# Macaron layer: top-2 expert feed-forward, time-mixing attention, top-2 expert feed-forward

A Trainium2 kernel in raw Bass, and a series of changes to it. Each change is traced through the code, then its result is given.

The kernel sends tokens through top-2 experts, a time-mixing attention block and the experts again, in seven runs that together make 177 tiles of 128 rows. The pool queue scatters rows to DRAM by expert, the sync queue loads them into `rin`, the tensor engine turns them and multiplies by expert weights into `pa`, `pb` and `py`, the scalar engine applies Silu and copies `py` to `yrow`, and the vector engine forms `h`. `down` runs `SKEW` = 3 tiles behind the up-projections, and each row of `yrow` is stored, and the tokens' rows are later gathered back. Normalisation, routing and attention steps are placed before and between the tiles by `make_plan`. The pool queue walks `TRANSFERS`, the other engines walk the same `PLAN`, and semaphores whose targets are tile numbers or counts over `PLAN` order the engines.

## The inputs

The reference program's inputs, by name, type and shape:

~~~text
L0_attn_x: float32 [8, 512, 128]
L0_attn_time_mix_k: float32 [1, 1, 128]
L0_attn_time_mix_v: float32 [1, 1, 128]
L0_attn_time_mix_r: float32 [1, 1, 128]
L0_attn_time_decay: float32 [128]
L0_attn_time_first: float32 [128]
L0_attn_Wk: float32 [128, 128]
L0_attn_Wv: float32 [128, 128]
L0_attn_Wr: float32 [128, 128]
L0_attn_Wo: float32 [128, 128]
L0_ffn_gate_w: float32 [128, 8]
L0_ffn_w1: float32 [8, 128, 512]
L0_ffn_w3: float32 [8, 128, 512]
L0_ffn_w2: float32 [8, 512, 128]
~~~

## The kernel

This version passes the check below. Parts that the changes do not touch are left out, as marked.

~~~python
from collections import Counter, namedtuple
from contextlib import ExitStack
import concourse.bass as bass
from concourse import mybir
ALU = mybir.AluOpType
ACT = mybir.ActivationFunctionType
AX = mybir.AxisListType
F32 = mybir.dt.float32
F16 = mybir.dt.float16
BF16 = mybir.dt.bfloat16
I32 = mybir.dt.int32
U8 = mybir.dt.uint8
P = 128
B, S, D = 8, 512, 128
E, F, TOPK = 8, 512, 2
FC = F // P
JU = S // P
FIRST = (2, 2, 2, 2)
SECOND = (3, 3, 2)
UNITS = FIRST + SECOND
R1 = len(FIRST)
RUNS = len(UNITS)
SET = tuple(r % R1 for r in range(RUNS))
SETS = max(SET) + 1
U0 = tuple(sum(UNITS[r // R1 * R1:r]) for r in range(RUNS))
UG = max(UNITS)
JG = UG * JU
T = 128
STEPS = tuple((u * S * TOPK + E * (T - 1)) // T for u in UNITS)
SINGLES = E + 1
PAIRS = tuple((n - SINGLES) // 2 for n in STEPS)
NQ = tuple(n + SINGLES for n in PAIRS)
ROWS = tuple(max(STEPS[g::R1]) * T for g in range(SETS))
START = tuple(sum(STEPS[:r]) for r in range(RUNS + 1))
QSTART = tuple(sum(NQ[:r]) for r in range(RUNS + 1))
TILES = START[RUNS]
assert all(n == 2 * p + SINGLES for n, p in zip(STEPS, PAIRS)) and len(SECOND) <= R1
UPW, DNW = 4 * F // 2, FC * D
WORDS = UPW + DNW
EPS = 1e-5
WS = 64.0
MAGIC = 0x5F3759DF
NEG = -1e30
BIG = 3e38
STEEP = 60.0
XSLOTS = 3
SLOTS = 3
YSLOTS = 4
RING = 6
SKEW = 3
NORM = ("stats", "rsqrt", "norm", "hi", "lo", "turn", "xnT", "logits", "keep")
MIX = ("combine", "mstats", "mrsqrt", "mnorm", "hi_m", "lo_m", "turn_m", "xT", "pk", "k", "pv", "v", "peak", "pr", "r",
       "gaps", "exps", "sum_a", "sum_b", "weigh", "divide", "divide2", "att", "out", "add")
CHOOSE = ("pick", "pick2", "count", "place", "place2", "scatter", "tiles", "weights")
FINISH = ("combine", "write")
MIX_DONE = MIX.index("att") + 1
NEEDS = {"turn": ("norm",), "pv": ("xT",), "pr": ("xT",), "peak": ("k",), "gaps": ("peak",), "sum_a": ("exps", "v"),
         "sum_b": ("exps",), "divide": ("weigh", "r"), "scatter": ("place2",), "tiles": ("place2",),
         "weights": ("pick2",)}
HOLDS = [("turn", "A", "xnT"), ("turn_m", "A", "xT"), ("pv", "A", "v"), ("out", "A", "add"), ("count", "A", "place2"),
         ("logits", "B", "keep"), ("pk", "B", "k"), ("pr", "B", "r"), ("count", "B", "place"),
         ("xnT", "xnT", "keep"), ("pick", "routing", "weights"), ("peak", "gaps", "exps"), ("exps", "exps", "weigh"),
         ("sum_a", "sums", "att")]
WORK = {"dve": {"combine": 2.6, "stats": 1.3, "mstats": 1.3, "rsqrt": 2.2, "mrsqrt": 2.2, "lo": 0.7, "lo_m": 0.7,
                "peak": 2.0, "gaps": 1.4, "sum_a": 1.9, "sum_b": 1.9, "weigh": 1.4, "divide": 1.6, "divide2": 1.8,
                "att": 1.6, "add": 0.7, "pick": 1.7, "pick2": 1.8, "place": 2.3, "place2": 2.0, "tiles": 0.9,
                "weights": 0.2},
        "act": {"norm": 1.7, "mnorm": 1.7, "hi": 0.6, "hi_m": 0.6, "xnT": 0.6, "keep": 0.2, "xT": 1.0, "k": 0.6,
                "v": 0.6, "r": 0.6, "exps": 4.3},
        "pe": {"turn": 0.45, "logits": 0.9, "turn_m": 0.85, "pk": 1.3, "pv": 1.3, "pr": 1.3, "count": 0.9, "out": 0.9},
        "sp": {"write": 0.0, "scatter": 0.0}}
ENGINE = {step: eng for eng in WORK for step in WORK[eng]}
UP, TURN, DOWN, COPY_T, COPY_Y, SILU, H = 0.67, 0.055, 0.92, 0.3, 0.28, 0.6, 0.69
HOP, LAND, SEND, LOAD = 0.1, 2.6, 1.1, 2.3
SLIP = {"dve": 6.5, "act": 2.6, "pe": 2.0}
SPACE = 1.5
EARLY = -1
LEAD = 2
def tile_of(t):
    run = max(r for r in range(RUNS) if START[r] <= t)
    i = t - START[run]
    if i < 2 * PAIRS[run]:
        return QSTART[run] + i // 2, i % 2, 2
    return QSTART[run] + i - PAIRS[run], 0, 1
TILE_OF = [tile_of(t) for t in range(TILES)]
FIRST_STEP = [next(t for t in range(TILES) if TILE_OF[t][0] == q) for q in range(QSTART[RUNS])]
def last_step(q):
    return FIRST_STEP[q] + TILE_OF[FIRST_STEP[q]][2] - 1
class Chain:
    def __init__(self, steps, run, unit, due, start, follows=()):
        self.steps, self.run, self.unit, self.due, self.start = steps, run, unit, due, start
        self.follows, self.ends = list(follows), {}
    def next(self):
        return self.steps[len(self.ends)] if len(self.ends) < len(self.steps) else None
    def end(self):
        return self.ends.get(self.steps[-1])
class Clock:
    def __init__(self):
        self.free = dict.fromkeys(("pe", "act", "dve", "sp", "pool"), 0.0)
        self.h, self.y, self.rT, self.turned = {}, {}, {}, {}
        self.rows = {0: 0.0}
        self.turn(0, 0.0)
    def turn(self, q, at):
        run, n = max(r for r in range(RUNS) if QSTART[r] <= q), TILE_OF[FIRST_STEP[q]][2]
        at = max(at, self.rows[run], self.rT.get(q - 1, 0.0))
        at += 2 * n * TURN
        self.free["act"] = self.rT[q] = max(self.free["act"], at + HOP) + n * COPY_T
        return at
    def tile(self, t):
        q, half, _ = TILE_OF[t]
        up1 = max(self.free["pe"], self.rT[q] + HOP, self.h.get(t - 2, 0.0) + HOP) + UP
        if t > SKEW:
            self.free["act"] = self.y[t - SKEW - 1] = max(self.free["act"], self.down + HOP) + COPY_Y
        turned = self.turn(q + 1, up1) if t + 1 < TILES and TILE_OF[t + 1][1] == 0 else up1
        up3 = turned + UP
        silu = max(self.free["act"], up1 + HOP) + SILU
        self.h[t] = self.free["dve"] = max(self.free["dve"], silu + HOP, up3 + HOP) + H
        self.free["act"], self.free["pe"] = silu, up3
        if t >= SKEW:
            self.free["pe"] = self.down = max(up3, self.y.get(t - SKEW - 1, 0.0) + HOP) + DOWN
def make_plan():
    chains, mixed, gathered = [], {}, {}
    def chain(*args):
        chains.append(Chain(*args))
        return chains[-1]
    def route(run, normed):
        chain(CHOOSE, run, 0, (START[run], 0), 0.0, normed)
    never = 1e9
    route(1, [])
    for run in range(2, R1):
        route(run, [chain(NORM, run, b, (START[run], 1), 0.0) for b in range(UNITS[run])])
    for g in range(R1):
        for b in range(UNITS[g]):
            u = U0[g] + b
            need = next(r for r in range(R1, RUNS) if U0[r] <= u < U0[r] + UNITS[r])
            mixed[u] = gathered[g, b] = chain(MIX, g, b, (START[need], 2 + u), never)
        for run in range(R1, RUNS):
            if U0[run] + UNITS[run] in range(U0[g] + 1, U0[g] + UNITS[g] + 1):
                route(run, [chain(NORM, run, b, (START[run], 1), 0.0, [mixed[U0[run] + b]])
                            for b in range(UNITS[run])])
    for run in range(R1, RUNS - 1):
        for b in range(UNITS[run]):
            gathered[run, b] = chain(FINISH, run, b, (START[min(run + 2, RUNS - 1)], 3), never)
    plan, first, one = [], range(UNITS[0]), range(UNITS[1])
    def soon(run, *steps):
        plan.extend((EARLY, step, run, b) for step, b in steps)
    soon(0, *(("stats", b) for b in first), ("rsqrt", 0), ("split", 0))
    soon(0, *((step, b) for b in first for step in ("norm", "turn")[:2 - min(b, 1)]))
    soon(0, ("xnT", 0), ("hi", 0), ("lo", 0), ("split", 1))
    for b in first:
        soon(0, *((step, b + 1) for step in ("turn", "hi", "lo") if b + 1 in first), ("logits", b), ("keep", b))
        soon(0, *((step, b + 1) for step in ("xnT",) if b + 1 in first))
    soon(0, ("split", 2), *((step, 0) for step in CHOOSE))
    soon(1, *(("stats", b) for b in one), ("rsqrt", 0))
    soon(0, ("split", 3), ("split", 4))
    soon(1, *((step, b) for b in one for step in ("norm", "turn", "xnT", "hi", "lo", "logits", "keep")))
    soon(0, *(("split", e) for e in range(5, E)))
    clock, transfers, waiting = Clock(), [], []
    free, held, freed = clock.free, {}, {}
    normed = []
    left = {run: UNITS[run] * JU * TOPK for run in range(1, RUNS)}
    def ready(c):
        step, ends = c.next(), c.ends
        lane = [other for other in chains[:chains.index(c)] if other.steps is c.steps]
        if step is None or c.start == never or any(len(other.ends) <= len(ends) for other in lane):
            return None
        times = [c.start] + [ends[need] for need in NEEDS.get(step, c.steps[max(len(ends) - 1, 0):len(ends)])
                             if need in ends]
        if not ends:
            times += [other.end() for other in c.follows]
        if step == "xT":
            times += [other.ends.get("att") for other in lane[:-1]]
        if step == "keep":
            times += [other.ends.get("pick2") for other in chains if other.steps is CHOOSE and other.run < c.run]
        if step in ("norm", "mnorm") and len(normed) >= XSLOTS:
            old = normed[-XSLOTS]
# ... lines 177 to 198 left out
    def ask(at, due, name, run, units):
        waiting.append([due, at, name, run, [(b, j, c) for b in units for j in range(JU) for c in range(TOPK)]])
    def send(tile, until):
        while True:
            now = [w for w in waiting if w[1] <= until and not (w[2] == "gather" and any(
                c.next() == "combine" for c in chains if c.unit == w[4][0][0] and gathered.get((c.run, c.unit)) is c
                and c.run < w[3]))]
# ... lines 206 to 215 left out
            if not many:
                waiting.remove(first)
                if name == "gather":
                    gathered[run, transfers[-1][3]].start = free["pool"] + LAND
# ... lines 220 to 236 left out
    for tile in range(TILES):
        clock.tile(tile)
# ... lines 239 to 259 left out
PLAN, TRANSFERS, _ = make_plan()
def count(steps, upto):
    order = [p[1:] for p in PLAN if p[1] in steps]
    return order.index(upto) + 1
def run_of(t):
    return max(r for r in range(RUNS) if START[r] <= t)
def wait(eng, sem, value):
    if not isinstance(value, int) or value > 0:
        eng.wait_ge(sem, value)
def in_order(tile, step, before_tiles=None):
    for _, name, run, b in (p for p in PLAN if p[0] == EARLY):
        step(name, run, b)
    if before_tiles:
        before_tiles()
    for t in range(TILES):
        tile(t)
        for _, name, run, b in (p for p in PLAN if p[0] == t):
            step(name, run, b)
def last_steps(step):
    for _, name, run, b in (p for p in PLAN if p[0] == TILES):
        step(name, run, b)
def macaron_kernel(nc, x, channel_vecs, att_w, gate, w1, w3, w2, out):
    with ExitStack() as ctx:
        def sb(name, shape, dt=F32):
            return ctx.enter_context(nc.sbuf_tensor(name, shape, dt))
        def ps(name, shape, dt=F32):
            return ctx.enter_context(nc.psum_tensor(name, shape, dt))
        def sem(name):
            return ctx.enter_context(nc.semaphore(name))
        rows_in = [nc.dram_tensor(f"rows_in{g}", (ROWS[g], 2 * D), F16, kind="Internal").ap() for g in range(SETS)]
        rows_out = [nc.dram_tensor(f"rows_out{g}", (ROWS[g], D), F32, kind="Internal").ap() for g in range(SETS)]
# ... lines 291 to 340 left out
        sil = sb("sil", [P, 2, FC * T])
        h = sb("h", [P, RING, FC * T])
        yrow = sb("yrow", [P, YSLOTS, D])
        yg = sb("yg", [P, UG, TOPK, JU, D])
        xT = sb("xT", [P, 2, 2, S + 2], F16)
        kk = sb("kk", [P, 2, S])
        vv = sb("vv", [P, 2, S])
        tr = sb("tr", [P, 2, S])
        stage_w = shared[:].rearrange("p (a k f) -> p a k f", a=2, k=E)
        used = [0]
        def part(cols):
            used[0] += cols
            return shared[:, used[0] - cols:used[0]]
        pp, aa, bb = (part(S + 1) for _ in range(3))
        dd, mn, e1, kv, num, den, tm, att = (part(S) for _ in range(8))
        mxx, e2 = (part(2 * S).rearrange("p (a s) -> p a s", a=2) for _ in range(2))
        pa = [ps(f"pa{q}", [P, FC * T]) for q in range(2)]
        pb = [ps(f"pb{q}", [P, FC * T]) for q in range(2)]
        pT = ps("pT", [P, 2, 2 * T], F16)
        py = ps("py", [P, D])
        bkA = ps("bkA", [P, S])
        bkB = ps("bkB", [P, S])
        s_x = [sem(f"x_in{g}") for g in range(R1)]
        s_gate = sem("gate_in")
        s_vecs = sem("vecs_in")
        s_attw = sem("att_w_in")
        s_stage = [sem(f"stage_in{i}") for i in range(E)]
        s_w2 = sem("w2_in")
        s_zrow = sem("zrow_made")
        s_fill = [sem(f"rows_zeroed{g}") for g in range(SETS)]
        s_rest = [sem(f"more_rows_zeroed{g}") for g in range(SETS)]
        s_const = sem("const_made")
        s_uphi = sem("up_hi_made")
        s_uplo = sem("up_lo_made")
        s_qf = sem("qkv_folded")
# ... lines 376 to 411 left out
        A_STEPS = ("turn", "turn_m", "pv", "out", "count")
        B_STEPS = ("logits", "pk", "pr", "count")
        NORMS = ("norm", "mnorm")
        RSQRTS = ("rsqrt", "mrsqrt")
        SPLITS = {"norm": "hi", "mnorm": "hi_m"}
        def units(run, b):
            u = U0[run] + b
            return u, slice(u * JU, (u + 1) * JU)
        def xn_slot(name, run, b):
            return (count(NORMS, (name, run, b)) - 1) % XSLOTS
        xv = x.rearrange("b (j p) d -> p (b j) d", p=P)
        def load_x(queue, g):
            js = slice(U0[g] * JU, (U0[g] + UNITS[g]) * JU)
            queue.dma_start(xres[:, js, :], xv[:, js, :]).then_inc(s_x[g], 16)
        def fill(queue, g, start, end, filled):
            rows = rows_in[g][start:end, :].rearrange("(r p) c -> p r c", p=P)
            queue.dma_start(rows, zrow[:, None, :].to_broadcast([P, (end - start) // P, 2 * D])).then_inc(filled[g], 16)
        @block.sync
        def _(sp):
            ov = out.rearrange("b (j p) d -> p (b j) d", p=P)
            def stage(e):
                for n, a in enumerate((w1, w3)):
                    sp.dma_start(stage_w[:, n, e, :], a[e, :, :]).then_inc(s_stage[e], 16)
            load_x(sp, 0)
            sp.dma_start(gate_w[:], gate).then_inc(s_gate, 16)
            sp.dma_start(vecs[:], channel_vecs).then_inc(s_vecs, 16)
            stage(0)
            stage(1)
            load_x(sp, 1)
            for e in range(2, E):
                stage(e)
            sp.wait_ge(s_zrow, 1)
            fill(sp, 0, 0, STEPS[0] * T, s_fill)
            sp.dma_start(att_raw[:], att_w).then_inc(s_attw, 16)
            for e in range(E):
                sp.dma_start(ffn_w[:, e, UPW:WORDS].rearrange("p (c d) -> p c d", d=D),
                             w2[e, :, :].rearrange("(c p) d -> p c d", p=P)).then_inc(s_w2, 16)
            def load(q):
                t = FIRST_STEP[q]
                run, n = run_of(t), TILE_OF[t][2]
                if t == START[run]:
                    sp.wait_ge(s_scat[SET[run]], 16 * TOPK * JU * sum(UNITS[SET[run]:run + 1:R1]))
                wait(sp, s_turn, q - SLOTS + 1)
                at = (t - START[run]) * T
                sp.dma_start(rin[:, q % SLOTS, 0:n, :],
                             rows_in[SET[run]][at:at + n * T, :].rearrange("(n p) c -> p n c", p=P)
                             ).then_inc(s_rin[q % SLOTS], 16)
            def store(t):
                run = run_of(t)
                at = (t - START[run]) * T
                sp.wait_ge(s_yrow, t + 1)
                sp.dma_start(rows_out[SET[run]][at:at + T, :], yrow[:, t % YSLOTS, :]
                             ).then_inc(s_yst[t % YSLOTS], 16)
            def step(name, run, b):
                if name == "write":
                    u, js = units(run, b)
                    sp.wait_ge(s_comb, count(("combine",), ("combine", run, b)))
                    sp.dma_start(ov[:, js, :], xres[:, js, :]).then_inc(s_out, 16)
            for q in range(SLOTS):
                load(q)
            for t in range(TILES + SKEW + 1):
                if t < TILES and TILE_OF[t][1] == 0 and TILE_OF[t][0] + SLOTS < QSTART[RUNS]:
                    load(TILE_OF[t][0] + SLOTS)
                if t > SKEW:
                    store(t - SKEW - 1)
                for _, name, run, b in (p for p in PLAN if p[0] == t < TILES):
                    step(name, run, b)
            last_steps(step)
            sp.wait_ge(s_out, 16 * B)
        @block.gpsimd
        def _(pool):
            pool.memset(ident[:], 0.0).then_inc(s_const, 1)
            pool.memset(upper[:], 0.0).then_inc(s_const, 1)
            pool.wait_ge(s_const, 2)
            pool.affine_select(out=ident[:], in_=ident[:], compare_op=ALU.not_equal, fill=1.0, base=0,
                               pattern=[[-1, P]], channel_multiplier=1).then_inc(s_const, 1)
            pool.affine_select(out=upper[:], in_=upper[:], compare_op=ALU.is_ge, fill=1.0, base=0,
                               pattern=[[-1, P]], channel_multiplier=1).then_inc(s_const, 1)
            pool.wait_ge(s_const, 4)
            pool.tensor_copy(ident16[:], ident[:]).then_inc(s_const, 1)
            pool.iota(e_desc[:], [[0, JG], [-1, E]], E, 0, allow_small_or_imprecise_dtypes=True).then_inc(s_const, 1)
            pool.iota(t_iota[:], [[1, max(PAIRS + (SINGLES,))], [0, E]], 0, 0, allow_small_or_imprecise_dtypes=True).then_inc(s_const, 1)
            def scatter(run, b, j, c):
                g = SET[run]
                at = (U0[run] + b) * JU + j
                if (b, j, c) == (0, 0, 0):
                    pool.wait_ge(s_slots, run + 1)
                    pool.wait_ge(s_lo, max(count(("lo", "lo_m"), ("lo", run, i)) for i in range(UNITS[run])))
                    pool.wait_ge(s_fill[g], 16)
                    if run >= R1 and ROWS[g] > STEPS[g] * T:
                        pool.wait_ge(s_rest[g], 16)
                pool.indirect_dma_start(
                    rows_in[g][:], bass.IndirectOffsetOnAxis(ap=slot[:, c, at:at + 1], axis=0),
                    parts[:, at, :], None).then_inc(s_scat[g], 16)
            def gather(run, b, j, c):
                at = (U0[run] + b) * JU + j
                if (b, j, c) == (0, 0, 0):
                    for k in range(YSLOTS):
                        pool.wait_ge(s_yst[k], 16 * len(range(k, START[run + 1], YSLOTS)))
                if (j, c) == (0, 0):
                    before = [p[1:] for p in PLAN if p[1] == "gather" and p[3] == b]
                    at_b = before.index(("gather", run, b))
                    if at_b:
                        pool.wait_ge(s_comb, count(("combine",), ("combine", before[at_b - 1][1], b)))
                pool.indirect_dma_start(
                    yg[:, b, c, j, :], None, rows_out[SET[run]][0:STEPS[run] * T, :],
                    bass.IndirectOffsetOnAxis(ap=slot[:, c, at:at + 1], axis=0)).then_inc(s_gat[b], 16)
            def every(run, units):
                return [(run, b, j, c) for b in units for j in range(JU) for c in range(TOPK)]
            for one in every(0, range(UNITS[0])):
                scatter(*one)
            for gate, name, *one in TRANSFERS:
                wait(pool, s_h, gate)
                if name == "scatter":
                    scatter(*one)
                else:
                    gather(*one)
            for one in every(RUNS - 1, range(UNITS[-1])):
                gather(*one)
        @block.scalar
        def _(act):
            act.wait_ge(s_vecs, 16)
            act.activation(wdec[:, 0:1], vecs[:, 3:4], ACT.Exp).then_inc(s_wexp, 1)
            def split(e):
                act.wait_ge(s_stage[e], 32)
                act.activation(up_w[:, e, 0::2, :], stage_w[:, :, e, :], ACT.Copy, scale=WS).then_inc(s_uphi, 1)
            def split_mix():
                act.wait_ge(s_qf, 1)
                act.activation(qkv_w[:, :, 0, :], qkv_f[:], ACT.Copy, scale=WS).then_inc(s_qhi, 1)
            def copy_T(q):
                n = TILE_OF[FIRST_STEP[q]][2] * T
                act.wait_ge(s_turn, q + 1)
                if q >= 2:
                    act.wait_ge(s_up3, last_step(q - 2) + 1)
                act.activation(rT[:, q % 2, :, 0:n], pT[:, :, 0:n], ACT.Copy).then_inc(s_rT, 1)
            def copy_y(t):
                act.wait_ge(s_y, t + 1)
                wait(act, s_yst[t % YSLOTS], 16 * (t // YSLOTS))
                act.activation(yrow[:, t % YSLOTS, :], py[:], ACT.Copy).then_inc(s_yrow, 1)
            def tile(t):
                if t > SKEW:
                    copy_y(t - SKEW - 1)
                if t + 1 < TILES and TILE_OF[t + 1][1] == 0:
                    copy_T(TILE_OF[t + 1][0])
                act.wait_ge(s_up1, t + 1)
                act.activation(sil[:, t % 2, :], pa[t % 2][:], ACT.Silu, scale=1.0 / WS).then_inc(s_sil, 1)
            def normalise(name, run, b):
                u, js = units(run, b)
                i, at = count(NORMS, (name, run, b)), xn_slot(name, run, b)
                scale = "mrsqrt" if name == "mnorm" else "rsqrt"
                act.wait_ge(s_rstd, count(RSQRTS, (scale, run, 0 if (scale, run < 2) == ("rsqrt", True) else b)))
                if i > XSLOTS:
                    order = [p[1:] for p in PLAN if p[1] in NORMS]
                    old, orun, ob = order[i - XSLOTS - 1]
                    act.wait_ge(s_lo, count(("lo", "lo_m"), ("lo" if old == "norm" else "lo_m", orun, ob)))
                    if old == "norm":
                        act.wait_ge(s_afull, count(A_STEPS, ("turn", orun, ob)))
                for j in range(JU):
                    ins = act.activation(xn[:, at, j, :], xres[:, js, :][:, j, :], ACT.Identity,
                                         bias=shift[:, u, j:j + 1], scale=rstd[:, u, j:j + 1])
                ins.then_inc(s_xn, 1)
            def step(name, run, b):
                u, js = units(run, b)
                me = (name, run, b)
                if name == "split":
                    split(b)
                if name in NORMS:
                    normalise(name, run, b)
                if name in ("hi", "hi_m"):
                    src = ("norm" if name == "hi" else "mnorm", run, b)
                    act.wait_ge(s_xn, count(NORMS, src))
                    act.activation(parts[:, js, 0:D], xn[:, xn_slot(*src), :, :], ACT.Copy).then_inc(s_hi, 1)
                if name == "xnT":
                    act.wait_ge(s_afull, count(A_STEPS, ("turn", run, b)))
                    wait(act, s_bfull, count(("xnT",), me) and last_logits(run, b))
                    act.activation(xnT[:], bkA[:], ACT.Copy).then_inc(s_aread, 1)
                if name == "keep":
                    act.wait_ge(s_bfull, count(B_STEPS, ("logits", run, b)))
                    wait(act, s_chosen, run)
                    act.activation(logit[:, b * JU:(b + 1) * JU, :],
                                   bkB[:, 0:JU * E].rearrange("p (j e) -> p j e", e=E), ACT.Copy).then_inc(s_bread, 1)
                if name == "count":
                    act.wait_ge(s_chosen, run + 1)
                    jg = JU * UNITS[run]
                    act.activation(ed[:, 0, 0:jg], ed[:, 1, 0:jg], ACT.Tanh, scale=0.5).then_inc(s_ed, 1)
                if name == "xT":
                    act.wait_ge(s_afull, count(A_STEPS, ("turn_m", run, b)))
                    act.activation(xT[:, u % 2, :, 2:S + 2], bkA[:].bitcast(F16).rearrange("p (h s) -> p h s", h=2),
                                   ACT.Copy).then_inc(s_aread, 1)
                if name == "k":
                    act.wait_ge(s_bfull, count(B_STEPS, ("pk", run, b)))
                    wait(act, s_att, count(("att",), ("att", run, b)) - 2)
                    act.activation(kk[:, u % 2, :], bkB[:], ACT.Copy, scale=1.0 / WS).then_inc(s_bread, 1)
                if name == "v":
                    act.wait_ge(s_afull, count(A_STEPS, ("pv", run, b)))
                    act.activation(vv[:, u % 2, :], bkA[:], ACT.Copy, scale=0.5 / WS).then_inc(s_aread, 1)
                if name == "r":
                    act.wait_ge(s_bfull, count(B_STEPS, ("pr", run, b)))
                    act.activation(tr[:, u % 2, :], bkB[:], ACT.Tanh, scale=0.5 / WS).then_inc(s_bread, 1)
                if name == "exps":
                    act.wait_ge(s_min, count(("gaps",), ("gaps", run, b)))
                    wait(act, s_sums, count(("weigh",), ("weigh", run, b)) - 1)
                    act.activation(e1, mn, ACT.Exp)
                    act.activation(e2[:], mxx[:], ACT.Exp, scale=-1.0).then_inc(s_exp, 1)
            def last_logits(run, b):
                i = count(("logits",), ("logits", run, b))
                order = [p[1:] for p in PLAN if p[1] == "logits"]
                return count(B_STEPS, order[i - 2]) if i >= 2 else 0
            def before_tiles():
                act.wait_ge(s_zrow, 1)
                for g in range(2, R1):
                    load_x(act, g)
                for g in range(1, R1):
                    fill(act, g, 0, STEPS[g] * T, s_fill)
                for g in range(SETS):
                    if ROWS[g] > STEPS[g] * T:
                        fill(act, g, STEPS[g] * T, ROWS[g], s_rest)
                copy_T(0)
                split_mix()
            in_order(tile, step, before_tiles=before_tiles)
            for t in range(TILES - SKEW - 1, TILES):
                copy_y(t)
        @block.vector
        def _(dve):
            chained = [0]
            def link(ins):
                chained[0] += 1
                ins.then_inc(s_chain, 1)
                dve.wait_ge(s_chain, chained[0])
            dve.memset(zrow[:], 0.0).then_inc(s_zrow, 1)
            dve.memset(ones16[:], 1.0)
            dve.memset(one_s[:], 1.0)
            dve.memset(pc[:, 0:1], 0.0)
            dve.memset(sc[:, 0:1], 0.0)
            dve.memset(wfull[:], 0.0)
            dve.memset(eid[:], 0)
            link(dve.memset(xT[:, :, :, 0:2], 0.0))
            def statistics(run, b):
                u, js = units(run, b)
                for j in range(JU):
                    ins = dve.bn_stats(stats[:, j, :], xres[:, js, :][:, j, :])
                link(ins)
                for j in range(JU):
                    ins = dve.bn_aggr(mv[:, u, j, :], stats[:, j, :])
                link(ins)
# ... lines 657 to 671 left out
            def parts_lo(name, run, b):
                u, js = units(run, b)
                src = ("norm" if name == "lo" else "mnorm", run, b)
                dve.wait_ge(s_xn, count(NORMS, src))
                dve.wait_ge(s_hi, count(("hi", "hi_m"), (SPLITS[src[0]], run, b)))
                dve.tensor_tensor(parts[:, js, D:2 * D], xn[:, xn_slot(*src), :, :], parts[:, js, 0:D],
                                  ALU.subtract).then_inc(s_lo, 1)
            def pick_expert(run, c):
                jg = JU * UNITS[run]
                lg, masked, first, picked = logit[:, 0:jg, :], rt[0][:, 0:jg, :], rt[1][:, 0:jg, :], picks[:, c, 0:jg, :]
                def per_token(v):
                    return v[:, 0:jg, None].to_broadcast([P, jg, E])
                if c == 0:
                    dve.wait_ge(s_const, 7)
                    dve.wait_ge(s_bread, max(count(B_STEPS, ("logits", run, b)) for b in range(UNITS[run])))
                src = masked if c else lg
                link(dve.tensor_reduce(mx[c][:, 0:jg], src, AX.X, ALU.max))
# ... lines 689 to 694 left out
                else:
                    wait(dve, s_ed, run)
                    dve.tensor_tensor(ed[:, 1, 0:jg], mx[1][:, 0:jg], mx[0][:, 0:jg], ALU.subtract)
                    dve.tensor_tensor(chosen[:, 0:jg, :], picks[:, 0, 0:jg, :], picks[:, 1, 0:jg, :],
# ... lines 699 to 719 left out
                def each(i):
                    return ne[:, i, None, :].to_broadcast([P, jg, E])
# ... lines 722 to 732 left out
            def tiles(run):
                np, nq = PAIRS[run], NQ[run]
                dve.tensor_tensor(tcmp[:, 0:np, :], t_iota[:, 0:np, :], pc[:, None, 1:].to_broadcast([P, np, E]),
                                  ALU.is_ge)
                link(dve.tensor_tensor(tcmp[:, np:nq, :], t_iota[:, 0:SINGLES, :],
                                       sc[:, None, 1:].to_broadcast([P, SINGLES, E]), ALU.is_ge))
                te = teid[:, 0:nq]
                link(dve.tensor_reduce(te, tcmp[:, 0:nq, :], AX.X, ALU.add))
                dve.tensor_scalar(eid[:, QSTART[run]:QSTART[run + 1]], te, float(E - 1), float(WORDS), ALU.min,
                                  ALU.mult).then_inc(s_eid, 1)
            def expert_weights(run):
                jg = JU * UNITS[run]
                js = slice(U0[run] * JU, U0[run] * JU + jg)
                dve.wait_ge(s_ed, run + 1)
                half = 0.25 / WS
                dve.tensor_scalar(wts[:, 0, js], ed[:, 0, 0:jg], -half, half, ALU.mult, ALU.add)
                dve.tensor_scalar(wts[:, 1, js], ed[:, 0, 0:jg], half, half, ALU.mult, ALU.add)
            def split(e):
                dve.wait_ge(s_uphi, e + 1)
                dve.scalar_tensor_tensor(up_w[:, e, 1::2, :], stage_w[:, :, e, :], WS, up_w[:, e, 0::2, :],
                                         ALU.mult, ALU.subtract).then_inc(s_uplo, 1)
# ... lines 754 to 769 left out
            def split_mix():
                dve.wait_ge(s_qf, 1)
                dve.wait_ge(s_qhi, 1)
                dve.scalar_tensor_tensor(qkv_w[:, :, 1, :], qkv_f[:], WS, qkv_w[:, :, 0, :],
                                         ALU.mult, ALU.subtract).then_inc(s_qlo, 1)
            def tile(t):
                dve.wait_ge(s_sil, t + 1)
                dve.wait_ge(s_up3, t + 1)
                if t >= RING:
                    dve.wait_ge(s_y, last_step(TILE_OF[t - RING][0]) + 1)
                dve.tensor_tensor(h[:, t % RING, :], sil[:, t % 2, :], pb[t % 2][:], ALU.mult).then_inc(s_h, 1)
            def combine(run, b):
                u, js = units(run, b)
# ... lines 783 to 793 left out
            def step(name, run, b):
# ... lines 795 to 824 left out
                if name == "gaps":
                    wait(dve, s_exp, count(("exps",), ("exps", run, b)) - 1)
                    dve.tensor_scalar(mn, dd, wdec[:, 1:2], 0.0, ALU.add, ALU.min)
                    dve.tensor_scalar(mxx[:, 0, :], dd, -STEEP, None, ALU.max)
                    dve.tensor_scalar(mxx[:, 1, :], dd, wdec[:, 1:2], 0.0, ALU.add, ALU.max).then_inc(s_min, 1)
                if name == "sum_a":
                    dve.wait_ge(s_exp, count(("exps",), ("exps", run, b)))
# ... lines 832 to 857 left out
            def tile_and_mix(t):
                tile(t)
                if t == 1:
                    split_mix()
# ... lines 862 to 864 left out
        def _(pe):
            pe.wait_ge(s_const, 7)
            weight_bytes = ffn_w[:].rearrange("p e w -> p (e w)").bitcast(U8)
            def turn_tile(q):
                pe.wait_ge(s_rin[q % SLOTS], 16 * (q // SLOTS + 1))
                wait(pe, s_rT, q)
                for n in range(TILE_OF[FIRST_STEP[q]][2]):
                    for part in range(2):
                        mm = pe.transpose(pT[:, part, n * T:(n + 1) * T],
                                          rin[:, q % SLOTS, n, part * D:(part + 1) * D], ident16[:])
                mm.then_inc(s_turn, 1)
            def up(t, bank, w):
                q, half, n = TILE_OF[t]
                cols = n * T
                for i in range(FC // n):
                    c = half * (FC // n) + i
                    for k, (wp, xp) in enumerate(((0, 0), (0, 1), (1, 0))):
                        at = 2 * ((w + wp) * F + c * P)
                        mm = pe.matmul(bank[:, i * cols:(i + 1) * cols],
                                       weight_bytes[:, bass.ds(experts[q] * 4 + at, 2 * P)].bitcast(F16),
                                       rT[:, q % 2, xp, 0:cols], start=(k == 0), stop=(k == 2))
                return mm
            def down(t):
                q, block, n = TILE_OF[t]
                cols, per = n * T, FC // n
                wait(pe, s_yrow, t)
                for c in range(FC):
                    w = weight_bytes[:, bass.ds(experts[q] * 4 + 4 * (UPW + c * D), 4 * D)].bitcast(F32)
                    at = c % per * cols + block * T
                    mm = pe.matmul(py[:], h[:, (FIRST_STEP[q] + c // per) % RING, at:at + T], w, start=(c == 0),
                                   stop=(c == FC - 1))
                mm.then_inc(s_y, 1)
            experts = {}
            def load_experts(run):
                pe.wait_ge(s_eid, run + 1)
                _, found = nc.values_load_multi_w_load_instructions(
                    eid[0:1, QSTART[run]:QSTART[run + 1]], engines=(mybir.EngineType.PE,), min_val=0,
                    max_val=(E - 1) * WORDS,
                    skip_runtime_bounds_check_because="tiles() writes a count of experts, at most E - 1, times WORDS")
                for k in range(NQ[run]):
                    experts[QSTART[run] + k] = found[k]
            def tile(t):
                q, half, _ = TILE_OF[t]
                if t in START:
                    load_experts(run_of(t))
                if half == 0:
                    pe.wait_ge(s_rT, q + 1)
                wait(pe, s_h, t - 1)
                up(t, pa[t % 2], 0).then_inc(s_up1, 1)
                if t + 1 < TILES and TILE_OF[t + 1][1] == 0:
                    turn_tile(TILE_OF[t + 1][0])
                up(t, pb[t % 2], 2).then_inc(s_up3, 1)
                if t >= SKEW:
                    down(t - SKEW)
            def bank_free(s_read, uses):
                wait(pe, s_read, uses - 1)
            def project(u, i, bank):
                n = 0
                for f, start in ((i, 2), (3 + i, 1)):
                    for wp, xp in ((0, 0), (0, 1), (1, 0)):
                        mm = pe.matmul(bank[:], qkv_w[:, f, wp, :], xT[:, u % 2, xp, start:start + S],
                                       start=(n == 0), stop=(n == 5))
                        n += 1
                return mm
            def step(name, run, b):
# ... lines 930 to 935 left out
                if name == "turn":
                    pe.wait_ge(s_xn, count(NORMS, ("norm", run, b)))
                    for j in range(JU):
                        mm = pe.transpose(bkA[:, j * P:(j + 1) * P], xn[:, xn_slot("norm", run, b), j, :], ident[:])
                    mm.then_inc(s_afull, 1)
                if name == "logits":
                    pe.wait_ge(s_gate, 16)
                    pe.wait_ge(s_aread, count(A_STEPS, ("turn", run, b)))
                    for j in range(JU):
                        mm = pe.matmul(bkB[:, j * E:(j + 1) * E], xnT[:, j * P:(j + 1) * P], gate_w[:],
                                       start=True, stop=True)
                    mm.then_inc(s_bfull, 1)
                if name == "count":
                    pe.wait_ge(s_chosen, run + 1)
                    jg = UNITS[run] * JU
                    flat = chosen[:].rearrange("p j e -> p (j e)")
                    for j in range(jg):
                        mm = pe.matmul(bkB[:, 0:E], ones16[:], flat[:, j * E:(j + 1) * E], start=(j == 0),
                                       stop=(j == jg - 1))
                    mm.then_inc(s_bfull, 1)
                    pe.matmul(bkA[:, 0:jg * E], upper[:], flat[:, 0:jg * E], start=True, stop=False)
                    for j in range(1, jg):
                        mm = pe.matmul(bkA[:, j * E:jg * E], ones16[:], flat[:, 0:(jg - j) * E], start=False,
                                       stop=(j == jg - 1))
                    mm.then_inc(s_afull, 1)
                if name == "turn_m":
                    pe.wait_ge(s_lo, count(("lo", "lo_m"), ("lo_m", run, b)))
                    a16 = bkA[:].bitcast(F16)
                    for part in range(2):
                        for j in range(JU):
                            mm = pe.transpose(a16[:, part * S + j * P:part * S + (j + 1) * P],
                                              parts[:, u * JU + j, part * D:(part + 1) * D], ident16[:])
                    mm.then_inc(s_afull, 1)
                if name == "pk":
                    pe.wait_ge(s_qlo, 1)
# ... lines 971 to 976 left out
                if name == "out":
                    pe.wait_ge(s_att, count(("att",), ("att", run, b)))
                    for j in range(JU):
                        mm = pe.matmul(bkA[:, j * P:(j + 1) * P], att[:, j * P:(j + 1) * P], att_raw[:, 3, :],
                                       start=True, stop=True)
                    mm.then_inc(s_afull, 1)
            def weights_in():
                turn_tile(0)
                pe.wait_ge(s_uplo, E)
                pe.wait_ge(s_w2, 16 * E)
            in_order(tile, step, before_tiles=weights_in)
            pe.wait_ge(s_h, TILES)
            for t in range(TILES - SKEW, TILES):
                down(t)
def kernel(L0_attn_x, L0_attn_time_mix_k, L0_attn_time_mix_v, L0_attn_time_mix_r, L0_attn_time_decay,
# ... lines 992 to 1008 left out
    args = [nc.dram_tensor(f"in_{n}", a.shape, mybir.dt.from_np(a.dtype), kind="ExternalInput").ap()
            for n, a in arrays.items()]
    out = nc.dram_tensor("out_0", (B, S, D), F32, kind="ExternalOutput").ap()
# ... lines 1012 to 1015 left out
~~~

## The check

Each version is built for the chip and then run in the instruction-level simulator with its race detector on. The run must end, and the outputs must be finite and agree with the reference within bounds. A version can fail by a data race (a PSUM bank conflict among them), a semaphore race, a deadlock, NaN or inf, wrong values, a read of memory that it has not written, or a refusal by the build. The simulator fills memory that was never written with NaN and refuses most reads of bytes that still belong to an earlier tile.

## Change 1, to the kernel above

~~~diff
--- before.py
+++ after.py
@@ -109,15 +109,15 @@
     def tile(self, t):
         q, half, _ = TILE_OF[t]
         up1 = max(self.free["pe"], self.rT[q] + HOP, self.h.get(t - 2, 0.0) + HOP) + UP
-        if t > SKEW:
-            self.free["act"] = self.y[t - SKEW - 1] = max(self.free["act"], self.down + HOP) + COPY_Y
         turned = self.turn(q + 1, up1) if t + 1 < TILES and TILE_OF[t + 1][1] == 0 else up1
         up3 = turned + UP
         silu = max(self.free["act"], up1 + HOP) + SILU
         self.h[t] = self.free["dve"] = max(self.free["dve"], silu + HOP, up3 + HOP) + H
         self.free["act"], self.free["pe"] = silu, up3
         if t >= SKEW:
-            self.free["pe"] = self.down = max(up3, self.y.get(t - SKEW - 1, 0.0) + HOP) + DOWN
+            down = max(up3, self.y.get(t - SKEW - 1, 0.0) + HOP) + DOWN
+            self.y[t - SKEW] = max(silu, down + HOP) + COPY_Y
+            self.free["act"], self.free["pe"] = self.y[t - SKEW], down
 def make_plan():
     chains, mixed, gathered = [], {}, {}
     def chain(*args):
@@ -549,12 +549,12 @@
                 wait(act, s_yst[t % YSLOTS], 16 * (t // YSLOTS))
                 act.activation(yrow[:, t % YSLOTS, :], py[:], ACT.Copy).then_inc(s_yrow, 1)
             def tile(t):
-                if t > SKEW:
-                    copy_y(t - SKEW - 1)
                 if t + 1 < TILES and TILE_OF[t + 1][1] == 0:
                     copy_T(TILE_OF[t + 1][0])
                 act.wait_ge(s_up1, t + 1)
                 act.activation(sil[:, t % 2, :], pa[t % 2][:], ACT.Silu, scale=1.0 / WS).then_inc(s_sil, 1)
+                if t >= SKEW:
+                    copy_y(t - SKEW)
             def normalise(name, run, b):
                 u, js = units(run, b)
                 i, at = count(NORMS, (name, run, b)), xn_slot(name, run, b)
@@ -629,7 +629,7 @@
                 copy_T(0)
                 split_mix()
             in_order(tile, step, before_tiles=before_tiles)
-            for t in range(TILES - SKEW - 1, TILES):
+            for t in range(TILES - SKEW, TILES):
                 copy_y(t)
         @block.vector
         def _(dve):
~~~

The change moves `copy_y` behind the Silu in the scalar engine's `tile`, one tile sooner, and adapts the `Clock` model and the tail loop. Two things are to be checked: whether the `s_y` and `s_yrow` waits of `copy_y` and `down` can always be met in the new order, and whether the loop and its tail together copy every tile out of `py` exactly once.

In tile `t` the scalar engine now runs `copy_T`, the Silu, then `copy_y(t - 3)`, which waits for `s_y` at `t - 2`. `down(t - 3)` raises that value at the end of the tensor engine's tile `t`. Before it in that tile, the engine needs `s_rT` and `s_h` at `t - 1`, both fed by scalar work of tiles up to `t - 1`, `s_yrow` at `t - 3`, which `copy_y(t - 4)` reached in tile `t - 1`, at a run's first tile `s_eid`, whose step is due in `PLAN` before it, and, where it calls `turn_tile`, `s_rin`, from a `load` that the sync queue issues ahead of its `store(t - 3)`. The `Clock` edit reaches the engines through `PLAN` and `TRANSFERS` and moves none of this tile work. Nothing it needs stands behind `copy_y(t - 3)`, so both waits are met.

`STEPS` sums to `TILES` = 177. In the loop `t` runs from 3 to 176 and copies tiles 0 to 173; the tail `range(TILES - SKEW, TILES)` copies 174, 175 and 176. That makes 177 increments of `s_yrow`, one per tile in ascending order. `down` is divided alike, 174 tiles in the loop and three behind it. In the tail `down(175)` waits for 175 copies and `copy_y(175)` for 176 downs, so each tile leaves `py` once, before the next is written.

Verdict: it passes the check.

Result: the version passed the check.

## Change 2, on top of change 1

~~~diff
--- before.py
+++ after.py
@@ -72,7 +72,7 @@
 ENGINE = {step: eng for eng in WORK for step in WORK[eng]}
 UP, TURN, DOWN, COPY_T, COPY_Y, SILU, H = 0.67, 0.055, 0.92, 0.3, 0.28, 0.6, 0.69
 HOP, LAND, SEND, LOAD = 0.1, 2.6, 1.1, 2.3
-SLIP = {"dve": 6.5, "act": 2.6, "pe": 2.0}
+SLIP = {"dve": 7.0, "act": 4.1, "pe": 1.4}
 SPACE = 1.5
 EARLY = -1
 LEAD = 2
@@ -629,7 +629,7 @@
                 copy_T(0)
                 split_mix()
             in_order(tile, step, before_tiles=before_tiles)
-            for t in range(TILES - SKEW, TILES):
+            for t in range(TILES - SKEW - 1, TILES):
                 copy_y(t)
         @block.vector
         def _(dve):
~~~

The change sets new `SLIP` values for all three engines and starts the scalar engine's tail loop of `copy_y` at `TILES - SKEW - 1`. Two things are to be checked: whether each tile is copied once, so that `s_yrow` counts tiles for `down` and `store`, and whether every `copy_y` in the tail reads `py` with no `down` writing it.

In the version it starts from, the scalar engine's `tile` calls `copy_y(t - SKEW)` for `t` from 3 to 176, so the loop copies tiles 0 to 173. `TILES` is 177, so the new tail `range(TILES - SKEW - 1, TILES)` runs from 173 to 176. Tile 173 is copied twice, and `s_yrow` gets 178 increments for 177 tiles. The `SLIP` values do not alter this count, since no `PLAN` step of the scalar engine calls `copy_y`.

The second `copy_y(173)` waits for `s_y` at 174 and for `s_yst[1]` at `16 * (173 // 4)`, both met for the first call. It writes `yrow[:, 1, :]` again, and no printed scalar line waits on `s_yrow`, so the two writes of `yrow` race.

`py` holds a second fault. The first copy brings `s_yrow` to 174, which releases `down(174)` to write `py` and `store(173)` to read the row, both against the repeated copy. The pair of copies is met first: the repeated call needs nothing more, while those two start only on the first copy's increment.

Verdict: it fails with a data race.

Result: the version failed with a data race.

~~~text
RaceCondition: Single-core race (core 0)
WRITE(yrow) without proper synchronization with prior op WRITE(yrow) which is Activation instruction #695, but this WRITE is only synchronized with Activation instructions through #693.
Prior Instruction I-3439 : ACT Activation wait:S[y_stored1]>=688 out=[dt.float32@yrow_set+128:[[512, 128], [1, 128]]] in=[dt.float32@py_set:[[128, 128], [1, 128]], 0, 1, 0] func=ActivationFunctionType.Copy  update:S[y_copied]++1
Current Instruction I-3442 : ACT Activation wait:S[y_stored1]>=688 out=[dt.float32@yrow_set+128:[[512, 128], [1, 128]]] in=[dt.float32@py_set:[[128, 128], [1, 128]], 0, 1, 0] func=ActivationFunctionType.Copy  update:S[y_copied]++1
~~~

## Change 3, to the kernel above

~~~diff
--- before.py
+++ after.py
@@ -887,7 +887,7 @@
             def down(t):
                 q, block, n = TILE_OF[t]
                 cols, per = n * T, FC // n
-                wait(pe, s_yrow, t)
+                wait(pe, s_yrow, t - 1)
                 for c in range(FC):
                     w = weight_bytes[:, bass.ds(experts[q] * 4 + 4 * (UPW + c * D), 4 * D)].bitcast(F32)
                     at = c % per * cols + block * T
~~~

The change lowers the value of `s_yrow` that `down(t)` waits for from `t` to `t - 1`. Two things are to be checked: whether the matmuls of `down(t)` write `py` only after `copy_y(t - 1)` has read it, and whether `py` holds tile `t` alone when `copy_y(t)` passes its wait on `s_y`.

`py` is one `[P, D]` fp32 buffer, 512 bytes of one bank. `down(t)` now waits for `s_yrow` at `t - 1`, which covers `copy_y(0)` to `copy_y(t - 2)`. For `down(1)` the value is 0, and `wait` skips it. The tensor engine runs `down(0)` at the end of tile 3 and `down(1)` at the end of tile 4. Its other waits in tile 4 are `s_rT` at 3 and `s_h` at 3, both fed by scalar work of tiles up to 3, while `copy_y(0)` opens the scalar engine's tile 4. Nothing puts the first matmul of `down(1)` behind that read of `py`. The PSUM page of the Trainium skill counts a TensorE write and a ScalarE read of one bank and quadrant at once as a collision.

`copy_y(0)` waits for `s_y` at 1, raised by `down(0)`. That shows that tile 0 has reached `py`, not that it is still there: `down(1)` starts with `start=(c == 0)` and overwrites the same 128 columns. Write and read of `py` are unordered, and the values can be lost too.

Verdict: it fails with a data race.

Result: the version failed with a data race.

~~~text
PsumBankConflict: PSUM bank conflict (core 0): PE WRITE(py) and the earlier Activation READ(py) both use PSUM bank 5, partitions 0-31, and nothing orders them: the earlier instruction is Activation instruction #55 and engine PE is only synchronized with Activation instructions through #52. Two engines may not access one 2048-byte PSUM bank within the same 32-partition quadrant at the same time, reads included and whether or not their bytes overlap (here partitions 0-127 on Activation and 0-127 on PE): the bank is one single-ported RAM per partition and the hardware does not arbitrate. On trn2 the NEFF runs to completion and NRT reports TRAINIUM_NC_ERROR_TYPE_PSUM_COLLISION (NRT_EXEC_COMPLETED_WITH_ERR, code 1004), a colliding read can return corrupted data and a colliding Activation or DVE write is mostly dropped; measured for every pairing of a PE write, an Activation read or write and a DVE read or write in one block, clean across quadrants and across banks. Order the two with a semaphore wait, or put them on different banks. (neuron-cc's scheduler fences such pairs, in a pass concourse does not run; Tile serializes the accesses to each PSUM bank.)
[cut]
~~~
